# A change to a kernel

A Trainium2 kernel in Tile. Each change is traced through the code before it is run; then its result is given, and at the end why.

## The inputs

From the reference program:

~~~python
kernel_name = 'mk_seq_preln_d2_jaxref_r8_551a5b'
~~~

The reference program's inputs, by name, type and shape:

~~~text
L0_attn_x: float32 [4, 512, 128]
L0_attn_norm_m_w: float32 [128]
L0_attn_in_proj_w: float32 [512, 128]
L0_attn_conv_w: float32 [256, 1, 4]
L0_attn_conv_b: float32 [256]
L0_attn_x_proj_w: float32 [33, 256]
L0_attn_dt_w: float32 [256, 1]
L0_attn_dt_b: float32 [256]
L0_attn_A_log: float32 [256, 16]
L0_attn_D_skip: float32 [256]
L0_attn_out_proj_w: float32 [128, 256]
L0_attn_norm_attn_w: float32 [128]
L0_attn_q_w: float32 [128, 128]
L0_attn_k_w: float32 [64, 128]
L0_attn_v_w: float32 [64, 128]
L0_attn_o_w: float32 [128, 128]
L0_attn_norm_ffn_w: float32 [128]
L0_attn_gate_w: float32 [341, 128]
L0_attn_up_w: float32 [341, 128]
L0_attn_down_w: float32 [128, 341]
L0_ffn_W_fc: float32 [512, 128]
L0_ffn_ln_w: float32 [512]
L0_ffn_ln_b: float32 [512]
L0_ffn_W_proj: float32 [128, 512]
L1_attn_W_in: float32 [128, 512]
L1_attn_conv_w: float32 [4, 1, 256]
L1_attn_conv_b: float32 [256]
L1_attn_W_x: float32 [256, 96]
L1_attn_W_dt: float32 [64, 256]
L1_attn_b_dt: float32 [256]
L1_attn_A_log: float32 [256, 16]
L1_attn_D: float32 [256]
L1_attn_W_out: float32 [256, 128]
L1_ffn_router_w: float32 [128, 8]
L1_ffn_router_b: float32 [8]
L1_ffn_w1: float32 [8, 128, 1024]
L1_ffn_w2: float32 [8, 512, 128]
~~~

## The kernel

This version passes the check below. Parts that the changes do not touch are left out, as marked.

~~~python
import bisect
import math
import re
from contextlib import ExitStack
import concourse.bass as bass
import concourse.tile as tile
from concourse import mybir
from concourse._compat import with_exitstack
F32 = mybir.dt.float32
I32 = mybir.dt.int32
BF16 = mybir.dt.bfloat16
U32 = mybir.dt.uint32
AF = mybir.ActivationFunctionType
ALU = mybir.AluOpType
AX = mybir.AxisListType
PSUM = bass.MemoryType.PSUM
DRAM = bass.MemoryType.DRAM
P = 128
B, T, D = 4, 512, 128
NT = T // P
INNER, NB = 256, 2
NS, KC = 16, 4
DTR1 = 64
HEADS, HD = 4, 32
FFN = 341
FCH = [(0, 128), (128, 128), (256, 85)]
HID, NHC = 512, 4
E, EF = 8, 512
GROUPS = ((0, 1), (2,), (3,))
NR = max(len(g) for g in GROUPS) * NT
NX = NT + E - 1
NG = 2
LATE = 2
SCL, OFF, PROB, NUM = D, D + 1, D + 2, D + 3
XW = D + 4
SCALE = HD ** -0.5
NEG = -1e30
_WIDTHS = [
# ... lines 39 to 47 left out
NV = _at
class Slot:
    def __init__(self, make, ring, bufs):
        self.make, self.ring, self.bufs = make, ring, bufs
        self.real, self.left, self.free, self.placed, self.turn = None, 0, 0.0, False, None
        self.reads, self.writes, self.sums, self.filling = [], [], [], True
class View:
    def __init__(self, slot, shape, box, dims, path=()):
        self.slot, self.shape, self.box, self.dims, self.path = slot, list(shape), box, dims, path
    def to(self, shape, name, *args, **k):
        return View(self.slot, shape, self.box, None, self.path + ((name, args, k),))
# ... lines 59 to 72 left out
    def rearrange(self, pattern, **sizes):
        left, right = (re.findall(r"\(([^)]*)\)|(\S+)", s) for s in pattern.split("->"))
        left, right = ([(a or b).split() for a, b in s] for s in (left, right))
        for names, n in zip(left, self.shape):
            known = math.prod(sizes.get(m, 1) for m in names)
            for m in names:
                sizes.setdefault(m, n // known)
        return self.to([math.prod(sizes[m] for m in names) for names in right], "rearrange", pattern, **sizes)
    def unsqueeze(self, at):
        return self.to(self.shape[:at] + [1] + self.shape[at:], "unsqueeze", at)
    def to_broadcast(self, shape):
        return self.to(shape, "to_broadcast", shape)
    def bitcast(self, dtype):
        return self.to(self.shape, "bitcast", dtype)
    def partition_broadcast(self, n):
        return self.to([n] + self.shape, "partition_broadcast", n)
    def real(self):
        v = self.slot.real
        for name, args, k in self.path:
            v = getattr(v, name)(*args, **k)
        return v
class Op:
    def __init__(self, engine, emit, cost, now):
        self.engine, self.emit, self.cost, self.now = engine, emit, cost, now
        self.deps, self.users, self.slots, self.table, self.bytes = set(), [], [], None, 0
        self.scatter, self.done = None, None
def real(v):
    if isinstance(v, View):
        return v.real()
    if isinstance(v, Op):
        return v.done
    return v
def width(v):
    return math.prod(v.shape[1:])
class Queue:
    def __init__(self, plan, name):
        self.plan, self.name = plan, name
    def __getattr__(self, what):
        return lambda *args, **k: self.plan.call(self.name, what, args, k)
class Plan:
    ENGINES = {
# ... lines 114 to 116 left out
    TABLES = {AF.Exp: "exp", AF.Ln: "exp", AF.Silu: "silu", AF.Gelu: "gelu"}
    SETS = {"exp": "natural_log_exp_and_others", "silu": "silu_and_others", "gelu": "gelu_and_others"}
    SWITCH = 1.35
    SPAN, BUSY = 3.4, 1.3
    def __init__(self, nc, tc):
        self.nc, self.tc, self.ops, self.now, self.made = nc, tc, [], 0.0, {}
        for e in self.ENGINES:
            setattr(self, e, Queue(self, e))
    def tile(self, pool, shape, dtype, tag, name, bufs):
        slot = Slot(lambda: pool.tile(shape, dtype, tag=tag, name=name, bufs=bufs), (pool.name, tag), bufs)
        slot.dtype = dtype
        if tag != "mm":
            slot.turn = self.made[slot.ring] = self.made.get(slot.ring, -1) + 1
        return View(slot, shape, tuple((0, n) for n in shape), list(range(len(shape))))
    def add(self, engine, emit, outs, ins, cost, after=()):
# ... lines 132 to 151 left out
        after = k.pop("after", ())
        out = k["out"] if "out" in k else args[0]
        outs = [v for v in (out, k.get("accum_out")) if isinstance(v, View)]
        rest = [v for v in list(args) + list(k.values()) if isinstance(v, View) and v is not out]
# ... lines 156 to 196 left out
    def order(self):
# ... lines 198 to 200 left out
        for i, op in enumerate(self.ops):
            op.key, op.wait, op.at = (op.now, i), len(op.deps), 0.0
            for d in op.deps:
                d.users.append(op)
# ... lines 205 to 271 left out
    def issue(self):
        table, pool, group = None, None, None
        fixed = {t for e, t in self.ENGINES.items() if e != "gpsimd"}
        with self.tc.manual_schedule(engines=fixed):
            for op in self.order():
                for s in op.slots:
                    if s.real is None:
                        s.real = s.make()
                if op.table and op.table != table:
                    table = op.table
                    self.nc.scalar.preload_act_table_set(self.SETS[table])
                if op.engine != "gpsimd":
                    op.done = op.emit()
                    continue
                if not (op.scatter and pool is not None and pool[-1].scatter == op.scatter):
                    group = pool
                    pool = []
                with ExitStack() as stack:
                    for o in group or ():
                        stack.enter_context(self.tc.issue_after(o.done.ins))
                    op.done = op.emit()
                pool.append(op)
class Net:
    def __init__(self, ctx, tc, a, out):
        self.tc, self.a, self.out = tc, a, out
        self.nc = self.plan = Plan(tc.nc, tc)
        def pool(name, bufs, **k):
            p = ctx.enter_context(tc.tile_pool(name=name, bufs=bufs, **k))
            return lambda shape, dtype, tag, name, bufs=bufs: self.plan.tile(p, shape, dtype, tag, name, bufs)
# ... lines 301 to 311 left out
    def c(self, name, shape, dtype=F32):
        return self.const(shape, dtype, tag=name, name=name)
    def t4(self, name, bufs=2):
        return self.tok([P, NT, D], F32, tag=name, name=name, bufs=bufs)
    def ft(self, name, shape, bufs=2, tag=None):
        return self.feat(shape, F32, tag=tag or name, name=name, bufs=bufs)
    def big(self, name, shape):
        return self.ft(name, shape, tag="big")
    def mm(self, name):
        return self.p_mm([P, T], F32, tag="mm", name=name)
    def mm4(self, name):
        return self.p_mm([P, NT, D], F32, tag="mm", name=name)
    def sm(self, name, shape, bufs=2):
        return self.small(shape, F32, tag=name, name=name, bufs=bufs)
    def vec(self, name):
        at, w = COLS[name]
        return self.vecs[:, at:at + w]
    def load(self, name, shape, view=None):
        t = self.c(f"w_{name}", shape)
        self.nc.sync.dma_start(out=t, in_=self.a[name] if view is None else view)
        return t
    def rows(self, name, chunks):
        w = self.a[name].shape[1]
        return self.load(name, [P, chunks, w], self.a[name].rearrange("(c p) n -> p c n", p=P))
# ... lines 336 to 341 left out
        self.ident = self.c("ident", [P, P])
# ... lines 343 to 377 left out
    def setup_rest(self):
# ... lines 379 to 423 left out
        self.before = self.c("before", [P, P], BF16)
# ... lines 425 to 451 left out
        self.sorted, self.filled = [], []
        for k, rows in enumerate(GROUPS):
            n = len(rows) * NT + E - 1
            d = self.dram([n * P, XW], F32, tag=f"sorted{k}", name=f"sorted{k}", bufs=1)
            for j in range(0, n, NX):
                m = min(NX, n - j)
                self.filled.append(nc.sync.dma_start(
                    out=d[j * P:(j + m) * P, :].rearrange("(j p) d -> p j d", p=P), in_=zero[:, :m, :]
                ))
            self.sorted.append(d)
    def projections(self, layer, win, dtr):
        nc = self.nc
        self.wz.append(self.load(f"z{layer}", [D, INNER], self.a[win][:, INNER:]))
        wx = self.ft("raw_in", [D, INNER], tag="pr", bufs=4)
        nc.sync.dma_start(out=wx, in_=self.a[win][:, :INNER])
        row = self.big("raw_cw", [P, KC, INNER])
        nc.sync.dma_start(
            out=row.rearrange("p k n -> p (k n)"), in_=self.a["cw_rows"][layer].partition_broadcast(P)
        )
        w = self.c(f"taps{layer}", [P, KC, INNER])
        nc.vector.tensor_tensor(w, row, wx.unsqueeze(1).to_broadcast([P, KC, INNER]), ALU.mult)
        self.taps.append(w)
        bc = self.ft("raw_bc", [P, NB, 2 * NS], tag="qT", bufs=1)
# ... lines 475 to 477 left out
        for at in (0, 64, 96):
            nc.gpsimd.tensor_copy(w[:, :, at:at + NS], bc[:, :, 0:NS])
        nc.gpsimd.tensor_copy(w[:, :, 32:32 + NS], bc[:, :, NS:2 * NS])
        self.wbc.append(w)
        down = self.ft("raw_down", [DTR1, INNER], tag="pr", bufs=4)
        up = self.ft("raw_up", [DTR1, INNER], tag="pr", bufs=4)
        nc.sync.dma_start(out=down[:dtr], in_=self.a[f"down{layer}"])
        nc.sync.dma_start(out=up[:dtr], in_=self.a[f"up{layer}"])
        ps = self.mm("step_ps").rearrange("p (c n) -> p c n", c=NB)
        for c in range(NB):
            nc.tensor.matmul(
                ps[:, c, :], lhsT=down[:dtr, c * P:(c + 1) * P], rhs=up[:dtr], start=True, stop=True
            )
        w = self.c(f"step{layer}", [P, NB, INNER])
        nc.scalar.copy(w, ps)
        self.step.append(w)
    def ternary(self, name, raw, shape):
        nc = self.nc
        col = self.c(f"abs_{name}", [P, 1])
        nc.vector.tensor_reduce(
            col, raw, AX.X if len(shape) == 2 else AX.XY, ALU.add, apply_absolute_value=True
        )
        ps = self.mm(f"abs_ps_{name}")
        nc.tensor.matmul(ps[:, 0:1], lhsT=self.ones[:, 0:1].to_broadcast([P, P]), rhs=col, start=True, stop=True)
        thr = self.c(f"thr_{name}", [P, 1])
        nc.vector.tensor_scalar(thr, ps[:, 0:1], 0.5 / (D * HID), 0.5e-6, ALU.mult, ALU.add)
        nthr = self.c(f"nthr_{name}", [P, 1])
        nc.vector.tensor_scalar(nthr, thr, -1.0, None, ALU.mult)
        low = self.big(f"low_{name}", shape)
        nc.vector.tensor_scalar(low, raw, nthr, None, ALU.is_lt)
        w = self.c(f"tern_{name}", shape)
        nc.vector.scalar_tensor_tensor(w, raw, thr, low, ALU.is_gt, ALU.subtract)
        return w
    def load_x(self, b):
        self.rows_x[b] = self.tok([P, NT, XW], F32, tag="x", name=f"x_{b}", bufs=B)
        self.x[b] = self.rows_x[b][:, :, :D]
        self.nc.sync.dma_start(out=self.x[b], in_=self.a["x"][b].rearrange("(t p) d -> p t d", p=P))
    def rstd(self, name, var, eps, r=None):
        nc = self.nc
        r = self.sm("r", [P, NT], bufs=4) if r is None else r
        ve = self.sm("ve", [P, NT], bufs=4)
        nc.gpsimd.tensor_scalar(ve, var, eps, None, ALU.add)
        nc.gpsimd.tensor_tensor(r, ve, self.nhalf, ALU.pow)
        return r
    def moments(self, name, parts):
        nc = self.nc
        mv = self.sm("mv", [P, NT, 2], bufs=4)
        for t, part in enumerate(parts):
            st = self.sm("st", [P, 6], bufs=4)
            nc.vector.bn_stats(st, part)
            nc.vector.bn_aggr(mv[:, t, :], st)
        return mv
    def shifted(self, y, x, mean, r, off=None):
        nc = self.nc
        off = self.sm("nm_r", [P, NT], bufs=4) if off is None else off
        nc.vector.scalar_tensor_tensor(off, mean, -1.0, r, ALU.mult, ALU.mult)
        for t in range(NT):
            nc.scalar.activation(
                y[:, t, :], x[:, t, :], AF.Identity, bias=off[:, t:t + 1], scale=r[:, t:t + 1]
            )
        return y
    def layernorm(self, name, x):
        mv = self.moments(name, [x[:, t, :] for t in range(NT)])
        return self.shifted(self.t4("ln"), x, mv[:, :, 0], self.rstd(name, mv[:, :, 1], 1e-5))
    def two_norms(self, x):
        nc = self.nc
        mv = self.moments("in", [x[:, t, :] for t in range(NT)])
        r = self.rstd("in", mv[:, :, 1], 1e-5)
        ms = self.sm("ms", [P, NT])
        nc.vector.tensor_tensor(ms, r, r, ALU.mult)
        nc.vector.tensor_tensor(ms, ms, mv[:, :, 1], ALU.mult)
        rr = self.rstd("m", ms, 1e-6)
        nc.vector.tensor_tensor(rr, rr, r, ALU.mult)
        y = self.shifted(self.t4("ln"), x, mv[:, :, 0], rr)
        return self.shifted(self.t4("h", bufs=4), x, mv[:, :, 0], r), y
    def rmsnorm(self, name, x):
        nc = self.nc
        ss = self.sm("ss", [P, NT], bufs=4)
        y = self.t4("ln")
        for t in range(NT):
            nc.scalar.activation(y[:, t, :], x[:, t, :], AF.Square, scale=D ** -0.5, accum_out=ss[:, t:t + 1])
        r = self.rstd(name, ss, 1e-6)
        for t in range(NT):
            nc.scalar.activation(y[:, t, :], x[:, t, :], AF.Identity, scale=r[:, t:t + 1])
        return y
    def transposed(self, x, scale=None, to=None):
        nc = self.nc
        ps = self.mm("tp")
        for t in range(NT):
            nc.tensor.transpose(ps[:, t * P:(t + 1) * P], x[:, t, :], self.ident)
        y = self.ft("xT", [P, T]) if to is None else to
        if scale is None:
            nc.scalar.copy(y, ps)
        else:
            nc.scalar.activation(y, ps, AF.Identity, scale=scale)
        return y
    def front(self, b, layer, x, scale=None):
        nc = self.nc
        cb, db = (self.vec(f"{n}{layer}") for n in ("cb", "db"))
        taps, wz, step = self.taps[layer], self.wz[layer], self.step[layer]
        xpad = self.xpad[self.fronts % 2]
        self.fronts += 1
        xT = self.transposed(x, scale, to=xpad[:, KC - 1:])
        yield
        xs = self.ft("xs", [P, NB, T])
        sz = self.ft("sz", [P, NB, T])
        conv, gate, back = [], [], self.backs[self.fronts - 3:self.fronts - 2] if self.fronts > 2 else []
        for c in range(NB):
# ... lines 586 to 591 left out
            conv.append(ps)
            yield
        for c, ps in enumerate(conv):
            nc.scalar.activation(xs[:, c, :], ps, AF.Silu, bias=cb[:, c:c + 1])
        for c in range(NB):
            ps = self.mm("z_ps")
            nc.tensor.matmul(ps, lhsT=wz[:, c * P:(c + 1) * P], rhs=xT, start=True, stop=True)
            gate.append(ps)
        for c, ps in enumerate(gate):
            nc.scalar.activation(sz[:, c, :], ps, AF.Silu)
        yield
        ps = self.mm("bc_ps")
        for c in range(NB):
            nc.tensor.matmul(
                ps, lhsT=self.wbc[layer][:, c, :], rhs=xs[:, c, :], start=(c == 0), stop=(c == NB - 1)
            )
        crow = self.ft("crow", [P, T], tag="f", bufs=2)
        nc.scalar.copy(crow[32:32 + NS, :], ps[32:32 + NS, :])
        cd = self.dram([NS, T], F32, tag="cd", name="cd")
        nc.sync.dma_start(out=cd, in_=crow[32:32 + NS, :])
        parts = self.feat([P, T], BF16, tag="parts", name="parts")
        rest = self.ft("rest", [P, T], tag="f", bufs=2)
        nc.scalar.copy(parts, ps)
        nc.vector.tensor_tensor(rest[64:, :], ps[64:, :], parts[64:, :], ALU.subtract)
        nc.vector.tensor_copy(parts[64:, :], rest[64:, :])
        nc.vector.tensor_tensor(parts[96:, :], rest[96:, :], parts[96:, :], ALU.subtract)
        yield
        delta = self.ft("delta", [P, NB, T])
        du = self.ft("du", [P, NB, T])
        v, e = du, self.ft("sp_e", [P, NB, T], bufs=1)
        for c in range(NB):
            ps = self.mm("dl_ps")
            for i in range(NB):
                nc.tensor.matmul(
                    ps, lhsT=step[:, i, c * P:(c + 1) * P], rhs=xs[:, i, :],
                    start=(i == 0), stop=(i == NB - 1),
                )
            nc.scalar.activation(v[:, c, :], ps, AF.Identity, bias=db[:, c:c + 1])
            nc.scalar.activation(e[:, c, :], ps, AF.Abs, bias=db[:, c:c + 1])
        yield
        nc.scalar.activation(e, e, AF.Exp, scale=-1.0)
        nc.scalar.activation(delta, e, AF.Ln, bias=1.0)
        nc.vector.scalar_tensor_tensor(v, v, 0.0, e, ALU.max, ALU.add)
        nc.gpsimd.tensor_tensor(delta, delta, e, ALU.subtract)
        nc.vector.scalar_tensor_tensor(e, e, -0.5, e, ALU.mult, ALU.mult)
        nc.vector.scalar_tensor_tensor(delta, delta, 0.0, e, ALU.min, ALU.max)
        nc.gpsimd.tensor_tensor(delta, v, delta, ALU.add)
        nc.gpsimd.tensor_tensor(du, delta, xs, ALU.mult)
        yield
        self.m[b] = xs, sz, delta, du, parts, cd
    def scan_states(self, b, layer):
        nc = self.nc
        xs, sz, delta, du, parts, cd = self.m[b]
        skip, neg_a = self.skip[layer], self.neg_a[layer]
        jobs = [(c, n) for c in range(NB) for n in range(0, NS, NG)]
        fed = {}
        added = layer == 0 or b < 2
        def feed(k):
            c, n = jobs[k]
            b_n = []
            for i in range(NG):
                t = self.p_b([P, T], F32, tag="b_n", name="b_n")
                nc.tensor.matmul(
                    t, lhsT=self.sel[:, n + i:n + i + 1].to_broadcast([P, P]), rhs=parts,
                    start=True, stop=True,
                )
                b_n.append(t)
            da = self.decay[k % 3]
            for i in range(NG):
                nc.scalar.activation(
                    da[:, i, 1:], delta[:, c, 1:], AF.Exp,
                    scale=neg_a[:, c * NS + n + i:c * NS + n + i + 1],
                )
            rep = self.scan([P, NG, T], F32, tag="rep", name="rep", bufs=3)
# ... lines 666 to 670 left out
        def drain(k):
            c, n = jobs[k]
            if n == 0:
                y[c] = self.p_y([P, T], F32, tag="y", name="y")
                nc.tensor.matmul(y[c], lhsT=skip[:, c, :], rhs=xs[:, c, :], start=True, stop=False)
            hs = done[k]
            for i in range(1 if added else NG):
                last = n + NG == NS and (added or i == NG - 1)
                nc.tensor.matmul(y[c], lhsT=self.ident, rhs=hs[:, i, :], start=False, stop=last)
            if n + NG == NS:
                nc.vector.tensor_tensor(xs[:, c, :], sz[:, c, :], y[c], ALU.mult)
        y, done = {}, {}
        feed(0)
        for k, (c, n) in enumerate(jobs):
            if k + 1 < len(jobs):
                feed(k + 1)
            b_n, da, rep = fed.pop(k)
            hs = self.scan([P, NG, T], F32, tag="hs", name="hs", bufs=4)
            for i, t in enumerate(b_n):
                nc.vector.tensor_tensor(t, t, du[:, c, :], ALU.mult)
                nc.vector.tensor_tensor_scan(hs[:, i, :], da[:, i, :], t, 0.0, ALU.mult, ALU.add)
            by = nc.vector if b + layer == B and k >= len(jobs) - LATE else nc.gpsimd
            by.tensor_tensor(hs, hs, rep, ALU.mult)
            if added:
                nc.gpsimd.tensor_tensor(hs[:, 0, :], hs[:, 0, :], hs[:, 1, :], ALU.add)
            done[k] = hs
            drain(k)
            yield
    def back(self, b, layer):
        nc = self.nc
        xs = self.m[b][0]
        wout = self.wout0 if layer == 0 else self.wout1
        po = self.mm4("out_ps")
        for t in range(NT):
            for c in range(NB):
                nc.tensor.matmul(
                    po[:, t, :], lhsT=xs[:, c, t * P:(t + 1) * P], rhs=wout[:, c, :],
                    start=(c == 0), stop=(c == NB - 1),
                )
        return po
    def front0(self, b):
        self.h[b], x = self.two_norms(self.x[b])
        yield
        yield from self.front(b, 0, x, self.vec("norm_m"))
    def scan0(self, b):
        yield from self.scan_states(b, 0)
    def back0(self, b):
        h = self.h[b]
        self.backs.append(self.nc.vector.tensor_tensor(h, h, self.back(b, 0), ALU.add))
    def attention(self, b):
        nc = self.nc
        h = self.h[b]
        x = self.rmsnorm("a", h)
        xT = self.transposed(x, self.vec("norm_a"))
        qT = self.ft("qT", [P, T], bufs=1)
        ps = self.mm("q_ps")
        nc.tensor.matmul(ps, lhsT=self.wq, rhs=xT, start=True, stop=True)
        nc.scalar.mul(qT, ps, SCALE)
        kT = self.ft("kT", [P, T], bufs=1)
        ps = self.mm("k_ps")
        nc.tensor.matmul(ps, lhsT=self.wk.rearrange("p h d -> p (h d)"), rhs=xT, start=True, stop=True)
        nc.scalar.copy(kT, ps)
        v = self.v
        ps = self.mm4("v_ps")
        for t in range(NT):
            nc.tensor.matmul(
                ps[:, t, :2 * HD], lhsT=xT[:, t * P:(t + 1) * P], rhs=self.wv, start=True, stop=True
            )
        nc.scalar.copy(v[:, :, :, :HD], ps[:, :, :2 * HD].rearrange("p t (g d) -> p t g d", g=2))
        yield
        o = self.ft("o", [P, NT, D], bufs=1)
        turned = []
        for tiles in ((0, 1), (2,), (3,)):
            for hd in range(HEADS):
                hp, g = slice(hd * HD, (hd + 1) * HD), hd // 2
                at = [0, 1][:len(tiles)]
                ps = self.mm("s_ps")
                pr = self.ft("pr", [P, T], bufs=4)
                nm = self.sm("nm", [P, 2], bufs=4)
                last = turned[-3:-2]
                for n, i in enumerate(tiles):
                    nk, k0 = (i + 1) * P, at[n] * P
                    nc.tensor.matmul(
                        ps[:, k0:k0 + nk], lhsT=qT[hp, i * P:nk], rhs=kT[hp, :nk], start=True, stop=False,
                        after=last,
                    )
                    nc.tensor.matmul(
                        ps[:, k0 + i * P:k0 + nk], lhsT=self.ident_b, rhs=self.causal, start=False, stop=True
                    )
                for n, i in enumerate(tiles):
                    nk, k0 = (i + 1) * P, at[n] * P
                    nc.vector.tensor_reduce(nm[:, n:n + 1], ps[:, k0:k0 + nk], AX.X, ALU.max, negate=True)
                    nc.scalar.activation(pr[:, k0:k0 + nk], ps[:, k0:k0 + nk], AF.Exp, bias=nm[:, n:n + 1])
                blocks = at[-1] + tiles[-1] + 1
                tp = self.mm("tp")
                for j in range(blocks):
                    last = nc.tensor.transpose(tp[:, j * P:(j + 1) * P], pr[:, j * P:(j + 1) * P], self.ident)
                turned.append(last)
                pT = self.ft("pT", [P, T], bufs=4)
                nc.scalar.copy(pT[:, :blocks * P], tp[:, :blocks * P])
                w = HD + 1
                for n, i in enumerate(tiles):
                    for j in range(i + 1):
                        nc.tensor.matmul(
                            tp[:, n * w:(n + 1) * w], lhsT=pT[:, (at[n] + j) * P:(at[n] + j + 1) * P],
                            rhs=v[:, j, g, :], start=(j == 0), stop=(j == i),
                        )
                m = len(tiles)
                po = tp[:, :m * w].rearrange("p (n w) -> p n w", w=w)
                rs = self.sm("rs", [P, 2, 1], bufs=4)
                nc.vector.reciprocal(rs[:, :m, :], po[:, :, HD:])
                nc.vector.tensor_tensor(
                    o[:, tiles[0]:tiles[0] + m, hp], po[:, :, :HD],
                    rs[:, :m, :].to_broadcast([P, m, HD]), ALU.mult,
                )
                yield
        oT = self.transposed(o)
        ps = self.mm4("oproj_ps")
        for t in range(NT):
            nc.tensor.matmul(
                ps[:, t, :], lhsT=oT[:, t * P:(t + 1) * P], rhs=self.wo, start=True, stop=True
            )
        nc.vector.tensor_tensor(h, h, ps, ALU.add)
    def ffn(self, b):
        nc = self.nc
        h = self.h[b]
        xT = self.transposed(self.rmsnorm("f", h), self.vec("norm_f"))
        hT = self.big("hT", [P, len(FCH), T])
        for i, (f0, fn) in enumerate(FCH):
            pg = self.mm("gate_ps")
            nc.tensor.matmul(pg[:fn, :], lhsT=self.wg[:, f0:f0 + fn], rhs=xT, start=True, stop=True)
            pu = self.mm("up_ps")
            nc.tensor.matmul(pu[:fn, :], lhsT=self.wu[:, f0:f0 + fn], rhs=xT, start=True, stop=True)
            sg = self.ft("sg", [P, T], bufs=1)
            nc.scalar.activation(sg[:fn, :], pg[:fn, :], AF.Silu)
            nc.vector.tensor_tensor(hT[:fn, i, :], sg[:fn, :], pu[:fn, :], ALU.mult)
        yield
        ps = self.mm4("down_ps")
        for t in range(NT):
            for i, (f0, fn) in enumerate(FCH):
                nc.tensor.matmul(
                    ps[:, t, :], lhsT=hT[:fn, i, t * P:(t + 1) * P], rhs=self.wd[:fn, i, :],
                    start=(i == 0), stop=(i == len(FCH) - 1),
                )
        nc.vector.tensor_tensor(h, h, ps, ALU.add)
        nc.gpsimd.tensor_tensor(self.x[b], self.x[b], h, ALU.add)
        yield
    def bitffn(self, b):
        nc = self.nc
        xT = self.transposed(self.layernorm("b", self.x[b]))
        g = self.big("gelu", [P, NT, HID])
        for t in range(NT):
            ps = self.mm("fc_ps")
            nc.tensor.matmul(ps, lhsT=xT[:, t * P:(t + 1) * P], rhs=self.wfc, start=True, stop=True)
            nc.scalar.activation(g[:, t, :], ps, AF.Gelu)
        yield
        mv = self.moments("h", [g[:, t, :] for t in range(NT)])
        r = self.rstd("h", mv[:, :, 1], 1e-5)
        self.shifted(g, g, mv[:, :, 0], r)
        gT = self.big("geluT", [P, NHC, T])
        lw, lb = self.vec("lnw"), self.vec("lnb")
        for c in range(NHC):
            tp = self.mm("tp")
            for t in range(NT):
                nc.tensor.transpose(tp[:, t * P:(t + 1) * P], g[:, t, c * P:(c + 1) * P], self.ident)
            nc.scalar.activation(
                gT[:, c, :], tp, AF.Identity, scale=lw[:, c:c + 1], bias=lb[:, c:c + 1]
            )
            yield
        ps = self.mm4("proj_ps")
        for t in range(NT):
            for c in range(NHC):
                nc.tensor.matmul(
                    ps[:, t, :], lhsT=gT[:, c, t * P:(t + 1) * P], rhs=self.wpr[:, c, :],
                    start=(c == 0), stop=(c == NHC - 1),
                )
        nc.vector.tensor_tensor(self.x[b], self.x[b], ps, ALU.add)
    def front1(self, b):
        x = self.layernorm("s", self.x[b])
        yield
        yield from self.front(b, 1, x)
    def scan1(self, b):
        yield from self.scan_states(b, 1)
    def back1(self, b):
        x = self.x[b]
        self.backs.append(self.nc.vector.tensor_tensor(x, x, self.back(b, 1), ALU.add))
    def route(self, b):
        nc = self.nc
        group, n = next((g, g.index(b)) for g in GROUPS if b in g)
        nr, ts = len(group) * NT, slice(n * NT, (n + 1) * NT)
        if n == 0:
            self.choice = (
                self.sm("hot", [P, NR, E], bufs=1)[:, :nr],
                self.small([P, NR, E], BF16, tag="hot_b", name="hot_b", bufs=1)[:, :nr],
            )
        hot, hb = (t[:, ts] for t in self.choice)
        x, row = self.x[b], self.rows_x[b]
        mv = self.moments("e", [x[:, t, :] for t in range(NT)])
        r = self.rstd("e", mv[:, :, 1], 1e-5, row[:, :, SCL])
        ln = self.shifted(self.t4("ln"), x, mv[:, :, 0], r, row[:, :, OFF])
        xT = self.transposed(ln)
        ps = self.mm4("router_ps")
        for t in range(NT):
            nc.tensor.matmul(
                ps[:, t, :E], lhsT=xT[:, t * P:(t + 1) * P], rhs=self.wr, start=True, stop=True
            )
        lg = self.sm("lg", [P, NT, E])
        nc.vector.tensor_tensor(lg, ps[:, :, :E], self.br.unsqueeze(1).to_broadcast([P, NT, E]), ALU.add)
        mx = self.sm("mx", [P, NT])
        nc.vector.tensor_reduce(mx, lg, AX.X, ALU.max)
        mxb = mx.unsqueeze(2).to_broadcast([P, NT, E])
        first = self.sm("first", [P, NT, E])
        nc.vector.tensor_tensor(first, lg, mxb, ALU.is_equal)
        nc.vector.tensor_tensor(first, first, self.index, ALU.mult)
        at = self.sm("at", [P, NT])
        nc.vector.tensor_reduce(at, first, AX.X, ALU.min)
        nc.vector.tensor_tensor(hot, self.index, at.unsqueeze(2).to_broadcast([P, NT, E]), ALU.is_equal)
        self.chosen = nc.vector.tensor_copy(hb, hot)
        nc.vector.tensor_tensor(lg, lg, mxb, ALU.subtract)
        nc.scalar.activation(lg, lg, AF.Exp)
        sum_e = self.sm("sum_e", [P, NT])
        nc.vector.tensor_reduce(sum_e, lg, AX.X, ALU.add)
        nc.vector.reciprocal(row[:, :, PROB], sum_e)
    def sort(self, group):
        nc = self.nc
        hot, hb = self.choice
        nr = len(group) * NT
        rk = self.mm("rank_ps")[:, :nr * E].rearrange("p (t e) -> p t e", e=E)
        nc.tensor.matmul(rk, lhsT=self.before, rhs=hb, start=True, stop=False)
        for s in range(1, nr):
            nc.tensor.matmul(
                rk[:, s:, :], lhsT=self.ones_b.to_broadcast([P, P]), rhs=hb[:, :nr - s, :], start=False, stop=(s == nr - 1)
            )
        ct = self.mm("count_ps")[:, :E]
        for t in range(nr):
            nc.tensor.matmul(ct, lhsT=self.ones_b.to_broadcast([P, P]), rhs=hb[:, t, :], start=(t == 0), stop=(t == nr - 1), after=[self.chosen])
        wide = lambda i, j: self.sm("wide", [P, NR * E], bufs=1)[:, :i * j].rearrange("p (i j) -> p i j", i=i)
        over = wide(E, nr)
        nc.vector.tensor_tensor(
            over, ct.unsqueeze(2).to_broadcast([P, E, nr]), self.steps_k[:, :, :nr], ALU.is_gt
        )
        tiles = self.sm("tiles", [P, E])
        nc.vector.tensor_reduce(tiles, over, AX.X, ALU.add)
        end = self.sm("end", [P, E])
        nc.vector.tensor_tensor_scan(end, self.ones[:, :E], tiles, 0.0, ALU.mult, ALU.add)
        far = self.sm("far", [P, E])
        nc.vector.tensor_tensor(far, end, tiles, ALU.subtract)
        nc.vector.scalar_tensor_tensor(far, far, -1.0, self.index[:, 0, :], ALU.add, ALU.subtract)
        at = wide(nr, E)
        nc.vector.tensor_scalar(at, rk, float(P), None, ALU.is_ge)
        nc.vector.tensor_tensor(at, at, far.unsqueeze(1).to_broadcast([P, nr, E]), ALU.mult)
        nc.vector.tensor_tensor(at, at, self.index[:, 0:1, :].to_broadcast([P, nr, E]), ALU.add)
        nc.vector.scalar_tensor_tensor(at, at, float(P), rk, ALU.mult, ALU.add)
        nc.vector.tensor_tensor(at, at, hot, ALU.mult)
        pos = self.sm("pos", [P, NR], bufs=1)[:, :nr]
        nc.vector.tensor_reduce(pos, at, AX.X, ALU.add)
        posi = self.small([P, NR], I32, tag="pos_i", name="pos_i")[:, :nr]
        nc.vector.tensor_scalar(posi, pos, float(E * P), None, ALU.add)
        past = wide(nr, E)
        nc.vector.tensor_tensor(
            past, end.unsqueeze(1).to_broadcast([P, nr, E]), self.slot[:, :nr, :], ALU.is_le
        )
        own = self.sm("own", [P, NR], bufs=1)[:, :nr]
        nc.vector.tensor_reduce(own, past, AX.X, ALU.add)
        nc.vector.tensor_scalar(own, own, float(E - 1), None, ALU.min)
# ... lines 936 to 944 left out
    def scatter(self, to, index, rows, others, after=(), name="", **k):
        def emit():
            put = self.plan.nc.gpsimd.indirect_dma_start(
                out=real(to), out_offset=bass.IndirectOffsetOnAxis(ap=real(index).bitcast(U32), axis=0),
                in_=real(rows), in_offset=None, **k,
            )
            for other in others:
                if other.done is not None:
                    self.tc.declare_no_dep(put.ins, other.done.ins, reason="every token has a place of its own")
            return put
        op = self.plan.add("gpsimd", emit, [], [index, rows], 1.3, after)
        op.scatter = name
        others.append(op)
    def weights(self, j, own, home="pT", home2="pr"):
        nc = self.nc
        sync = self.plan.nc.sync
        e, after = None, []
# ... lines 962 to 965 left out
        def fetch(part, name, at):
            n = part.shape[1]
            def emit():
                of = self.a[name][bass.ds(e.done, 1) if e else slice(j, j + 1)].rearrange("o p n -> (o p) n")
                return sync.dma_start(out=real(part), in_=of[:, at:at + n])
            nc.add("sync", emit, [part], [], 0.45, after).bytes = 4 * P * n
# ... lines 972 to 982 left out
    def ahead(self):
        self.early = []
        for home in (("sz", "qT"), ("delta", "kT"), ("du", "sg"), ("xs", "f"), ("big", "f"), ("big", "o")):
            self.early.append(self.weights(len(self.early), None, *home))
            yield
    def experts(self, group):
# ... lines 989 to 993 left out
        def fetch(xg, j):
            get = real_nc.sync.dma_start(out=real(xg), in_=real(srt[j * P:(j + 1) * P, :]))
            for put in puts:
                self.tc.add_manual_dep(
                    get.ins, put.done.ins.name,
                    mybir.DependencyInfo(mybir.DependencyClass.Sync, mybir.DependencyReason.DATA),
                )
            return get
# ... lines 1002 to 1015 left out
        def down(j, w, sa, xg):
# ... lines 1017 to 1023 left out
            nc.vector.scalar_tensor_tensor(
                yj, ps[:, :D], xg[:, PROB:PROB + 1], xg[:, :D], ALU.mult, ALU.add
            )
            self.scatter(
                self.flat, xg[:, NUM:], yj, self.stored, name="out", bounds_check=B * T - 1, oob_is_err=False
            )
        ahead, last = load(0), None
        for j in range(nx):
            w, xj, xg = ahead
            pa = self.mm4("a_ps")
            for f in range(EF // P):
                nc.tensor.matmul(
                    pa[:, f, :], lhsT=w[0][:, f * P:(f + 1) * P], rhs=xj, start=True, stop=True
                )
            sa = self.ft("sa", [P, EF // P, P], bufs=2)
            nc.scalar.activation(sa, pa, AF.Silu)
            pg = self.mm4("g_ps")
            for f in range(EF // P):
                nc.tensor.matmul(
                    pg[:, f, :], lhsT=w[1][:, f * P:(f + 1) * P], rhs=xj, start=True, stop=True
                )
            nc.vector.tensor_tensor(sa, sa, pg, ALU.mult)
            if last is not None:
                down(j - 1, *last)
            last = w, sa, xg
            if j + 1 < nx:
                ahead = load(j + 1)
            yield
        down(nx - 1, *last)
    def first(self, b):
        self.back0(b)
        yield from self.attention(b)
    def dense(self, b):
        yield from self.ffn(b)
        yield from self.bitffn(b)
    def second(self, b):
        self.back1(b)
        self.route(b)
        yield
    def run(self):
        self.h, self.m = [None] * B, [None] * B
        self.fronts, self.backs, self.stored = 0, [], []
        self.plan.now = -2.0
        self.setup()
        for _ in self.front0(0):
            pass
        stages = [(0.0, 0.5, self.setup_rest())]
        for b in range(B):
            stages += [(b, 0.9, self.scan0(b)), (B + b, 0.9, self.scan1(b))]
            if b > 0:
                stages.append((b - 0.99, 0.4, self.front0(b)))
            stages.append((b + 1, 0.95, self.first(b)))
            stages.append((b + 2, 0.95, self.dense(b)))
            stages.append((b + 3.01, 0.4, self.front1(b)))
            stages.append((b + B + 1, 0.1, self.second(b)))
        stages.append((2 * B - 0.7, 0.5, self.ahead()))
        for group in GROUPS:
            at = group[-1] + B + 1
            stages.append((at + 0.02, 0.01, self.sort(group)))
            stages.append((at + 0.3, 0.06 * NX, self.experts(group)))
        collect(self.plan, stages)
        self.plan.issue()
def steps(g):
    return {
        "scan0": 16, "scan1": 16, "front0": 8, "front1": 8, "first": 15, "dense": 8, "second": 1,
        "sort": 1, "experts": NX, "setup_rest": 5, "ahead": 6,
    }[g.__name__]
def collect(plan, stages):
    due = [[at, long / steps(g), g] for at, long, g in stages]
    while due:
        s = min(due, key=lambda s: s[0])
        plan.now = s[0]
        s[0] += s[1]
        if next(s[2], s) is s:
            due.remove(s)
@with_exitstack
def tile_net(ctx: ExitStack, tc: tile.TileContext, a, out):
    Net(ctx, tc, a, out).run()
def _layout(i):
# ... lines 1103 to 1105 left out
    def col(v):
        v = v.reshape(-1, P, *v.shape[1:])
        return np.swapaxes(v, 0, 1).reshape(P, -1)
    vecs = {
        "norm_m": col(g[l0 + "norm_m_w"]), "norm_a": col(g[l0 + "norm_attn_w"]),
        "norm_f": col(g[l0 + "norm_ffn_w"]),
        "cb0": col(g[l0 + "conv_b"]), "db0": col(g[l0 + "dt_b"]), "al0": col(g[l0 + "A_log"]),
        "ds0": col(g[l0 + "D_skip"]), "lnw": col(g[f0 + "ln_w"]), "lnb": col(g[f0 + "ln_b"]),
# ... lines 1114 to 1132 left out
def kernel(**inputs):
# ... lines 1134 to 1137 left out
    a = {
        k[3:]: nc.dram_tensor(k, v.shape, mybir.dt.from_np(v.dtype), kind="ExternalInput").ap()
        for k, v in arrays.items()
    }
    out = nc.dram_tensor("out", (B, T, D), F32, kind="ExternalOutput").ap()
# ... lines 1143 to 1147 left out
~~~

## The check

Each version is built for the chip and then run in the instruction-level simulator with its race detector on. The run must end, and the outputs must be finite and agree with the reference within bounds. A version can fail by a data race, a semaphore race, a deadlock, NaN or inf, wrong values, a read of memory that it has not written, or a refusal by the build. The simulator fills memory that was never written with NaN and refuses most reads of bytes that still belong to an earlier tile. Tile gives a tile its slot at its first write; tiles of one tag take their slots in the order in which the code first writes them, while other ready work may be reordered; a deadlock over slots is found when the kernel is built.

## Change 1, to the kernel above

~~~diff
--- before.py
+++ after.py
@@ -512,14 +512,14 @@
         self.rows_x[b] = self.tok([P, NT, XW], F32, tag="x", name=f"x_{b}", bufs=B)
         self.x[b] = self.rows_x[b][:, :, :D]
         self.nc.sync.dma_start(out=self.x[b], in_=self.a["x"][b].rearrange("(t p) d -> p t d", p=P))
-    def rstd(self, name, var, eps, r=None):
+    def rstd(self, var, eps, r=None, scale=1.0):
         nc = self.nc
         r = self.sm("r", [P, NT], bufs=4) if r is None else r
         ve = self.sm("ve", [P, NT], bufs=4)
-        nc.gpsimd.tensor_scalar(ve, var, eps, None, ALU.add)
+        nc.gpsimd.tensor_scalar(ve, var, scale, eps, ALU.mult, ALU.add)
         nc.gpsimd.tensor_tensor(r, ve, self.nhalf, ALU.pow)
         return r
-    def moments(self, name, parts):
+    def moments(self, parts):
         nc = self.nc
         mv = self.sm("mv", [P, NT, 2], bufs=4)
         for t, part in enumerate(parts):
@@ -527,36 +527,42 @@
             nc.vector.bn_stats(st, part)
             nc.vector.bn_aggr(mv[:, t, :], st)
         return mv
-    def shifted(self, y, x, mean, r, off=None):
+    def less(self, mean, scale=-1.0):
+        nm = self.sm("nmean", [P, NT], bufs=4)
+        self.nc.gpsimd.tensor_scalar(nm, mean, scale, None, ALU.mult)
+        return nm
+    def shifted(self, y, x, nmean, r, off=None):
         nc = self.nc
         off = self.sm("nm_r", [P, NT], bufs=4) if off is None else off
-        nc.vector.scalar_tensor_tensor(off, mean, -1.0, r, ALU.mult, ALU.mult)
+        nc.gpsimd.tensor_tensor(off, nmean, r, ALU.mult)
         for t in range(NT):
             nc.scalar.activation(
                 y[:, t, :], x[:, t, :], AF.Identity, bias=off[:, t:t + 1], scale=r[:, t:t + 1]
             )
         return y
-    def layernorm(self, name, x):
-        mv = self.moments(name, [x[:, t, :] for t in range(NT)])
-        return self.shifted(self.t4("ln"), x, mv[:, :, 0], self.rstd(name, mv[:, :, 1], 1e-5))
+    def layernorm(self, x):
+        mv = self.moments([x[:, t, :] for t in range(NT)])
+        nm = self.less(mv[:, :, 0])
+        return self.shifted(self.t4("ln"), x, nm, self.rstd(mv[:, :, 1], 1e-5))
     def two_norms(self, x):
         nc = self.nc
-        mv = self.moments("in", [x[:, t, :] for t in range(NT)])
-        r = self.rstd("in", mv[:, :, 1], 1e-5)
+        mv = self.moments([x[:, t, :] for t in range(NT)])
+        nm = self.less(mv[:, :, 0])
+        r = self.rstd(mv[:, :, 1], 1e-5)
         ms = self.sm("ms", [P, NT])
-        nc.vector.tensor_tensor(ms, r, r, ALU.mult)
-        nc.vector.tensor_tensor(ms, ms, mv[:, :, 1], ALU.mult)
-        rr = self.rstd("m", ms, 1e-6)
-        nc.vector.tensor_tensor(rr, rr, r, ALU.mult)
-        y = self.shifted(self.t4("ln"), x, mv[:, :, 0], rr)
-        return self.shifted(self.t4("h", bufs=4), x, mv[:, :, 0], r), y
-    def rmsnorm(self, name, x):
+        nc.gpsimd.tensor_tensor(ms, r, r, ALU.mult)
+        nc.gpsimd.tensor_tensor(ms, ms, mv[:, :, 1], ALU.mult)
+        rr = self.rstd(ms, 1e-6)
+        nc.gpsimd.tensor_tensor(rr, rr, r, ALU.mult)
+        y = self.shifted(self.t4("ln"), x, nm, rr)
+        return self.shifted(self.t4("h", bufs=4), x, nm, r), y
+    def rmsnorm(self, x):
         nc = self.nc
         ss = self.sm("ss", [P, NT], bufs=4)
         y = self.t4("ln")
         for t in range(NT):
             nc.scalar.activation(y[:, t, :], x[:, t, :], AF.Square, scale=D ** -0.5, accum_out=ss[:, t:t + 1])
-        r = self.rstd(name, ss, 1e-6)
+        r = self.rstd(ss, 1e-6)
         for t in range(NT):
             nc.scalar.activation(y[:, t, :], x[:, t, :], AF.Identity, scale=r[:, t:t + 1])
         return y
@@ -613,7 +619,7 @@
         rest = self.ft("rest", [P, T], tag="f", bufs=2)
         nc.scalar.copy(parts, ps)
         nc.vector.tensor_tensor(rest[64:, :], ps[64:, :], parts[64:, :], ALU.subtract)
-        nc.vector.tensor_copy(parts[64:, :], rest[64:, :])
+        nc.scalar.copy(parts[64:, :], rest[64:, :])
         nc.vector.tensor_tensor(parts[96:, :], rest[96:, :], parts[96:, :], ALU.subtract)
         yield
         delta = self.ft("delta", [P, NB, T])
@@ -626,16 +632,16 @@
                     ps, lhsT=step[:, i, c * P:(c + 1) * P], rhs=xs[:, i, :],
                     start=(i == 0), stop=(i == NB - 1),
                 )
-            nc.scalar.activation(v[:, c, :], ps, AF.Identity, bias=db[:, c:c + 1])
+            nc.scalar.activation(v[:, c, :], ps, AF.Relu, bias=db[:, c:c + 1])
             nc.scalar.activation(e[:, c, :], ps, AF.Abs, bias=db[:, c:c + 1])
         yield
         nc.scalar.activation(e, e, AF.Exp, scale=-1.0)
         nc.scalar.activation(delta, e, AF.Ln, bias=1.0)
-        nc.vector.scalar_tensor_tensor(v, v, 0.0, e, ALU.max, ALU.add)
-        nc.gpsimd.tensor_tensor(delta, delta, e, ALU.subtract)
-        nc.vector.scalar_tensor_tensor(e, e, -0.5, e, ALU.mult, ALU.mult)
-        nc.vector.scalar_tensor_tensor(delta, delta, 0.0, e, ALU.min, ALU.max)
-        nc.gpsimd.tensor_tensor(delta, v, delta, ALU.add)
+        nc.gpsimd.tensor_tensor(v, v, e, ALU.add)
+        nc.gpsimd.tensor_tensor(delta, e, delta, ALU.subtract)
+        nc.scalar.activation(e, e, AF.Square, scale=0.5 ** 0.5)
+        nc.vector.scalar_tensor_tensor(delta, delta, 0.0, e, ALU.max, ALU.min)
+        nc.gpsimd.tensor_tensor(delta, v, delta, ALU.subtract)
         nc.gpsimd.tensor_tensor(du, delta, xs, ALU.mult)
         yield
         self.m[b] = xs, sz, delta, du, parts, cd
@@ -720,7 +726,7 @@
     def attention(self, b):
         nc = self.nc
         h = self.h[b]
-        x = self.rmsnorm("a", h)
+        x = self.rmsnorm(h)
         xT = self.transposed(x, self.vec("norm_a"))
         qT = self.ft("qT", [P, T], bufs=1)
         ps = self.mm("q_ps")
@@ -740,16 +746,17 @@
         yield
         o = self.ft("o", [P, NT, D], bufs=1)
         turned = []
-        for tiles in ((0, 1), (2,), (3,)):
-            for hd in range(HEADS):
-                hp, g = slice(hd * HD, (hd + 1) * HD), hd // 2
-                at = [0, 1][:len(tiles)]
+        for i in range(NT):
+            nk, w = (i + 1) * P, HD + 1
+            many = HEADS // (1, 2, 4, 4)[i]
+            weights = []
+            for h0 in range(0, HEADS, many):
                 ps = self.mm("s_ps")
                 pr = self.ft("pr", [P, T], bufs=4)
-                nm = self.sm("nm", [P, 2], bufs=4)
+                nm = self.sm("nm", [P, HEADS], bufs=4)[:, :many]
                 last = turned[-3:-2]
-                for n, i in enumerate(tiles):
-                    nk, k0 = (i + 1) * P, at[n] * P
+                for n in range(many):
+                    hp, k0 = slice((h0 + n) * HD, (h0 + n + 1) * HD), n * nk
                     nc.tensor.matmul(
                         ps[:, k0:k0 + nk], lhsT=qT[hp, i * P:nk], rhs=kT[hp, :nk], start=True, stop=False,
                         after=last,
@@ -757,33 +764,36 @@
                     nc.tensor.matmul(
                         ps[:, k0 + i * P:k0 + nk], lhsT=self.ident_b, rhs=self.causal, start=False, stop=True
                     )
-                for n, i in enumerate(tiles):
-                    nk, k0 = (i + 1) * P, at[n] * P
-                    nc.vector.tensor_reduce(nm[:, n:n + 1], ps[:, k0:k0 + nk], AX.X, ALU.max, negate=True)
-                    nc.scalar.activation(pr[:, k0:k0 + nk], ps[:, k0:k0 + nk], AF.Exp, bias=nm[:, n:n + 1])
-                blocks = at[-1] + tiles[-1] + 1
+                m = many * nk
+                nc.vector.tensor_reduce(
+                    nm, ps[:, :m].rearrange("p (n k) -> p n k", n=many), AX.X, ALU.max, negate=True
+                )
+                for n in range(many):
+                    ks = slice(n * nk, (n + 1) * nk)
+                    nc.scalar.activation(pr[:, ks], ps[:, ks], AF.Exp, bias=nm[:, n:n + 1])
                 tp = self.mm("tp")
-                for j in range(blocks):
-                    last = nc.tensor.transpose(tp[:, j * P:(j + 1) * P], pr[:, j * P:(j + 1) * P], self.ident)
+                for j in range(0, m, P):
+                    last = nc.tensor.transpose(tp[:, j:j + P], pr[:, j:j + P], self.ident)
                 turned.append(last)
                 pT = self.ft("pT", [P, T], bufs=4)
-                nc.scalar.copy(pT[:, :blocks * P], tp[:, :blocks * P])
-                w = HD + 1
-                for n, i in enumerate(tiles):
-                    for j in range(i + 1):
-                        nc.tensor.matmul(
-                            tp[:, n * w:(n + 1) * w], lhsT=pT[:, (at[n] + j) * P:(at[n] + j + 1) * P],
-                            rhs=v[:, j, g, :], start=(j == 0), stop=(j == i),
-                        )
-                m = len(tiles)
-                po = tp[:, :m * w].rearrange("p (n w) -> p n w", w=w)
-                rs = self.sm("rs", [P, 2, 1], bufs=4)
-                nc.vector.reciprocal(rs[:, :m, :], po[:, :, HD:])
-                nc.vector.tensor_tensor(
-                    o[:, tiles[0]:tiles[0] + m, hp], po[:, :, :HD],
-                    rs[:, :m, :].to_broadcast([P, m, HD]), ALU.mult,
-                )
-                yield
+                nc.scalar.copy(pT[:, :m], tp[:, :m])
+                weights += [pT[:, n * nk:(n + 1) * nk] for n in range(many)]
+                if h0 + many < HEADS:
+                    yield
+            for hd in range(HEADS):
+                for j in range(i + 1):
+                    nc.tensor.matmul(
+                        tp[:, hd * w:(hd + 1) * w], lhsT=weights[hd][:, j * P:(j + 1) * P],
+                        rhs=v[:, j, hd // 2, :], start=(j == 0), stop=(j == i),
+                    )
+            po = tp[:, :HEADS * w].rearrange("p (n w) -> p n w", w=w)
+            rs = self.sm("rs", [P, HEADS, 1], bufs=4)
+            nc.vector.reciprocal(rs, po[:, :, HD:])
+            nc.vector.tensor_tensor(
+                o[:, i, :].rearrange("p (n d) -> p n d", n=HEADS), po[:, :, :HD],
+                rs.to_broadcast([P, HEADS, HD]), ALU.mult,
+            )
+            yield
         oT = self.transposed(o)
         ps = self.mm4("oproj_ps")
         for t in range(NT):
@@ -794,7 +804,7 @@
     def ffn(self, b):
         nc = self.nc
         h = self.h[b]
-        xT = self.transposed(self.rmsnorm("f", h), self.vec("norm_f"))
+        xT = self.transposed(self.rmsnorm(h), self.vec("norm_f"))
         hT = self.big("hT", [P, len(FCH), T])
         for i, (f0, fn) in enumerate(FCH):
             pg = self.mm("gate_ps")
@@ -817,17 +827,20 @@
         yield
     def bitffn(self, b):
         nc = self.nc
-        xT = self.transposed(self.layernorm("b", self.x[b]))
+        xT = self.transposed(self.layernorm(self.x[b]))
         g = self.big("gelu", [P, NT, HID])
+        sums = self.sm("ss", [P, NT], bufs=4)
         for t in range(NT):
             ps = self.mm("fc_ps")
             nc.tensor.matmul(ps, lhsT=xT[:, t * P:(t + 1) * P], rhs=self.wfc, start=True, stop=True)
-            nc.scalar.activation(g[:, t, :], ps, AF.Gelu)
-        yield
-        mv = self.moments("h", [g[:, t, :] for t in range(NT)])
-        r = self.rstd("h", mv[:, :, 1], 1e-5)
-        self.shifted(g, g, mv[:, :, 0], r)
+            nc.scalar.activation(g[:, t, :], ps, AF.Gelu, accum_out=sums[:, t:t + 1])
+        yield
         gT = self.big("geluT", [P, NHC, T])
+        nm = self.less(sums, -1.0 / HID)
+        ss = self.sm("ss", [P, NT], bufs=4)
+        for t in range(NT):
+            nc.scalar.activation(gT[:, t, :], g[:, t, :], AF.Square, bias=nm[:, t:t + 1], accum_out=ss[:, t:t + 1])
+        self.shifted(g, g, nm, self.rstd(ss, 1e-5, scale=1.0 / HID))
         lw, lb = self.vec("lnw"), self.vec("lnb")
         for c in range(NHC):
             tp = self.mm("tp")
@@ -846,7 +859,7 @@
                 )
         nc.vector.tensor_tensor(self.x[b], self.x[b], ps, ALU.add)
     def front1(self, b):
-        x = self.layernorm("s", self.x[b])
+        x = self.layernorm(self.x[b])
         yield
         yield from self.front(b, 1, x)
     def scan1(self, b):
@@ -865,9 +878,10 @@
             )
         hot, hb = (t[:, ts] for t in self.choice)
         x, row = self.x[b], self.rows_x[b]
-        mv = self.moments("e", [x[:, t, :] for t in range(NT)])
-        r = self.rstd("e", mv[:, :, 1], 1e-5, row[:, :, SCL])
-        ln = self.shifted(self.t4("ln"), x, mv[:, :, 0], r, row[:, :, OFF])
+        mv = self.moments([x[:, t, :] for t in range(NT)])
+        nm = self.less(mv[:, :, 0])
+        r = self.rstd(mv[:, :, 1], 1e-5, row[:, :, SCL])
+        ln = self.shifted(self.t4("ln"), x, nm, r, row[:, :, OFF])
         xT = self.transposed(ln)
         ps = self.mm4("router_ps")
         for t in range(NT):
@@ -1085,7 +1099,7 @@
         self.plan.issue()
 def steps(g):
     return {
-        "scan0": 16, "scan1": 16, "front0": 8, "front1": 8, "first": 15, "dense": 8, "second": 1,
+        "scan0": 16, "scan1": 16, "front0": 8, "front1": 8, "first": 14, "dense": 8, "second": 1,
         "sort": 1, "experts": NX, "setup_rest": 5, "ahead": 6,
     }[g.__name__]
 def collect(plan, stages):
~~~

### Trace

1. The hunks, in order.
- `rstd`: drops `name`; `ve = var*scale + eps` on GpSimd; tags "r", "ve".
- `less`: new tag "nmean" [128,4], bufs 4; `shifted` forms `off` on GpSimd from the negated mean; `two_norms` moves three products to GpSimd.
- `front`: the bf16 copy `parts[64:]` moves to ScalarE.
- `front`: softplus rewritten with Relu, Square and swapped signs; `v`, `e`, `delta`.
- `attention`: loop over query tile `i`, `many` heads per "s_ps" bank; "nm" [128,4], "rs" [128,4,1]; "pT" tiles kept in `weights`; output groups in the last `tp`.
- `ffn`, `front1`, `route`: new signatures.
- `bitffn`: mean and variance through `accum_out` into tag "ss"; `gT` allocated earlier as scratch.
- `steps`: "first" 15 to 14.

2. Norm helpers. Old: `off = mean * -1.0 * r`. New: `nm = mean * -1.0`, `off = nm * r`, the same value. With `scale=1.0`, `ve` is `var + eps`. In `route`, `self.rstd(mv[:, :, 1], 1e-5, row[:, :, SCL])` still binds the third argument to `r`. The new GpSimd operands (`mv`, `ms`, `rr`, `nm`, `off`, `sums`, `row` among them) are SBUF tiles. Every printed caller uses the new signatures; `setup` and `setup_rest` are partly left out. In `two_norms` one "nmean" tile serves both `shifted` calls and is written by `less` first.

3. Softplus. With z = ps + db, e = exp(-|z|), L = ln(1+e). Old: v = max(z,0) + e; delta = max(min(L - e, 0), -e²/2); result v + delta. New: v = relu(z) + e; delta = e - L; `Square` with scale √0.5 gives e²/2; `ALU.max, ALU.min` gives min(max(e - L, 0), e²/2), the negative of the old clamp; `delta = v - delta`. Identical. The in-place Square overwrites `e` after two GpSimd reads on the same tile, a dependency that Tile tracks; `add` and `call` are partly left out. The Trainium skill, page "ScalarE: Activation LUTs", lists relu among the cheap functions present in every table set; for Square's set membership it does not say. The copy `parts[64:, :]` keeps partitions 64 to 127 on both sides, fp32 in and bf16 out in SBUF.

4. `bitffn`. `sums[:, t]` receives the sum of Gelu over 512 columns; `nm = -sums/512`. `Square` with `bias=nm` yields (g - mean)², summed into `ss`; `ve = ss/512 + 1e-5`. `gT[:, t, :]` is 512 wide (T) and `g[:, t, :]` 512 wide (HID), NHC = NT = 4, so shapes agree. All four `gT[:, c, :]` are rewritten by the later activations before "proj_ps" reads them. Can the ring "big" (bufs 2) hold it? `g` and `gT` were live together already, since transposes read `g` while `gT` fills. Both `yield` positions are unchanged and `gT` stays in the same segment, so the ring order across rows is as before. "ss" has four slots; `sums` lives across one yield and is freed by `less`.

5. Attention counts. `many` = 4, 2, 1, 1 for i = 0..3; `nk` = 128, 256, 384, 512; `m` = 512, 512, 384, 512, all within [128,512]. Head groups: 1, 2, 4, 4, giving 11 yields, plus one after the projections: 12. The constant says 14 and the old one 15 for 13 yields; both exceed the count by 2, and `collect` only uses it for spacing. `weights` holds at most four "pT" tiles, with `bufs=4`; they fit, and their readers follow in the same code path. At i = 1, `weights` = pT0[0:256], pT0[256:512], pT1[0:256], pT1[256:512], heads 0 to 3 in order.

6. Value matmuls. `tp[:, hd*33:(hd+1)*33]` spans columns 0 to 131 of one bank. Does head 1's `start=True` spoil head 0? The Trainium skill, page "PSUM — Partial Sum Buffer", states that a first matmul clears the written-bits of the bank and leaves the data, and that matmuls start and complete in program order. Head 0's group ends at `j == i` before head 1 begins in the code; whether `order` (partly left out) keeps that sequence cannot be read. The lhsT operand `weights[hd]` uses all 128 partitions, so these writes share one row tile. The last `pT` copy reads `tp[:, :m]` before these overwrite it. `rs` and `o[:, i, :]` are fully written: 4 × 32 = 128 columns.

7. Score matmuls. Now `hp = slice((h0 + n) * HD, (h0 + n + 1) * HD)` varies with `n` inside one `ps`. Before, `hp` was fixed per `ps`: both tiles of (0,1) used one head. At i = 0, h0 = 0:
- n = 0: lhsT `qT[0:32, 0:128]`, out `ps[:, 0:128]`, then the causal matmul on `ps[:, 0:128]`.
- n = 1: lhsT `qT[32:64, 0:128]`, out `ps[:, 128:256]`.
- n = 2: partitions 64:96, out `ps[:, 256:384]`.
- n = 3: partitions 96:128, out `ps[:, 384:512]`.
`ps` is [128,512] fp32, 2048 bytes per partition, one bank, all four quadrants written each time. At i = 1, heads 0 and 1 (row tiles 0, 32) share one bank, heads 2 and 3 another. At i = 2, 3 each head has a bank of its own.

8. Are those writes ordered? The operand's start partition selects the row tile, so four row tiles (0, 32, 64, 96) write one bank. The PSUM page of the Trainium skill says different row tiles may not access one bank at the same time, that software must synchronise them, and that such a pair of one tiling mode raises a collision in one bank × quadrant. Tile gives two TensorE instructions queue order only. The columns are disjoint, so no data dependency joins head n to head n+1. `after=last` names a transpose of an earlier group (`turned[-3:-2]`, empty for the first two groups), not a neighbour in this bank. One full-height matmul with `self.ident_b` sits between two heads in program order, but it carries no semaphore wait, and in-order start and completion does not exclude overlap in time. The old code had the pairing of a 32-row matmul with the full-height causal one; the pairing of two distinct 32-row tiles in one bank is new, and no printed line separates them.

9. Written-bits in that bank. Head 1's `start=True` clears the bits after head 0's causal add; head 0's data stays and is only read by `tensor_reduce` and Exp. Values would be right if the sequence holds. The rearranged read `ps[:, :m]` covers only written columns: 512, 512, 384, 512.

10. Weighing. The arithmetic of steps 2 to 6 is equivalent, slot rings fit, and SBUF growth is about 128 bytes per partition. The one open finding is steps 7 and 8: TensorE writes from different row tiles into one PSUM bank without a wait, met at i = 0 of row 0's attention on every schedule. A refusal at build or a slot deadlock from the shifted step spacing is possible but not shown by any printed line. The intervening causal matmul and the omitted parts of `call` leave room for a pass. The forecast is a PSUM bank conflict reported as a data race.

Verdict before the run: it fails with a data race (chance of passing: 36 in 100).

### Result

The version failed with a data race.

~~~text
PsumBankConflict: PSUM bank conflict (core 0): PE WRITE(s_ps_940) and the earlier PE WRITE(s_ps_940) both use PSUM bank 1, partitions 0-31, and nothing orders them: the earlier instruction is PE instruction #182 and engine PE is only synchronized with PE instructions through #173. PSUM collision: two Tensor Engine matmuls from different row tiles (stationary operands at SBUF partitions 0 and 32, tiling mode 32x128) write the same PSUM bank quadrant (partitions 0-127 and 0-127) without ordering. The PE array runs different row tiles of one tiling mode concurrently; on trn2 this is NRT error 1004 (PSUM_COLLISION) at 4 or more fp32 columns per matmul and silently wrong sums at 1-2 columns.
Prior Instruction I-941 :  PE Matmult wait:S[Activation_49]>=115 out=[dt.float32@s_ps_940_set:[[512, 128], [1, 128]]] in=[dt.float32@kT_931_set:[[512, 32], [1, 128]], dt.float32@qT_921_set:[[512, 32], [1, 128]]] start_tensor_calc=True stop_tensor_calc=False tile_size=(32, 128) tile_position=(0, 0) 
Current Instruction I-947 :  PE Matmult out=[dt.float32@s_ps_940_set+128:[[512, 128], [1, 128]]] in=[dt.float32@kT_931_set+16384:[[512, 32], [1, 128]], dt.float32@qT_921_set+16384:[[512, 32], [1, 128]]] start_tensor_calc=True stop_tensor_calc=False tile_size=(32, 128) tile_position=(32, 0) 
~~~

## Trying a fix

Step 8 found this. `s_ps_940` is the `s_ps` bank of i = 0: I-941 is head 0 at position (0, 0), I-947 head 1 at (32, 0) and 128 columns on, and PE is synchronized only through #173, short of #182. Heads sharing a bank at i = 1 have the same slip; one bank per head mends both.

~~~diff
--- before.py
+++ after.py
@@ -752,24 +752,20 @@
             weights = []
             for h0 in range(0, HEADS, many):
-                ps = self.mm("s_ps")
                 pr = self.ft("pr", [P, T], bufs=4)
                 nm = self.sm("nm", [P, HEADS], bufs=4)[:, :many]
                 last = turned[-3:-2]
                 for n in range(many):
-                    hp, k0 = slice((h0 + n) * HD, (h0 + n + 1) * HD), n * nk
+                    hp, ks = slice((h0 + n) * HD, (h0 + n + 1) * HD), slice(n * nk, (n + 1) * nk)
+                    ps = self.mm("s_ps")
                     nc.tensor.matmul(
-                        ps[:, k0:k0 + nk], lhsT=qT[hp, i * P:nk], rhs=kT[hp, :nk], start=True, stop=False,
+                        ps[:, :nk], lhsT=qT[hp, i * P:nk], rhs=kT[hp, :nk], start=True, stop=False,
                         after=last,
                     )
                     nc.tensor.matmul(
-                        ps[:, k0 + i * P:k0 + nk], lhsT=self.ident_b, rhs=self.causal, start=False, stop=True
+                        ps[:, i * P:nk], lhsT=self.ident_b, rhs=self.causal, start=False, stop=True
                     )
+                    nc.vector.tensor_reduce(nm[:, n:n + 1], ps[:, :nk], AX.X, ALU.max, negate=True)
+                    nc.scalar.activation(pr[:, ks], ps[:, :nk], AF.Exp, bias=nm[:, n:n + 1])
                 m = many * nk
-                nc.vector.tensor_reduce(
-                    nm, ps[:, :m].rearrange("p (n k) -> p n k", n=many), AX.X, ALU.max, negate=True
-                )
-                for n in range(many):
-                    ks = slice(n * nk, (n + 1) * nk)
-                    nc.scalar.activation(pr[:, ks], ps[:, ks], AF.Exp, bias=nm[:, n:n + 1])
                 tp = self.mm("tp")
                 for j in range(0, m, P):
~~~

Each score bank now sees one 32-row tile, and a slot is reused only after its readers; the packing of `pr`, transposes and outputs stays. Score tiles per row rise from 11 to 16 in tag "mm", whose buffer count is left out, but each is read without waiting for another head. A slot deadlock, or a later fault in the rewritten norms, softplus or value matmuls that this race hid, is the remaining risk. Chance of passing: 77 in 100.

The patched version passed the check.

The run confirms that one `s_ps` tile per head removes the conflict, and the check found no deadlock or second fault behind it; the patched version was not run on a chip. The patch cures the fault and adds no explicit wait between heads of one group, although a head may have to wait for a free "mm" slot, whose count is left out. It gives up the shared score bank and the single `tensor_reduce` over several heads at i = 0 and 1; the packed `pr`, transposes and joint output tile stay.

## Why change 1 failed

The rule that decides the case comes from the message and from the page that step 8 cites: different row tiles of one tiling mode may not write the same PSUM bank quadrant at the same time, and software must synchronise them. For the detector, disjoint columns, queue order and a causal matmul in between supply no such order.

The original kernel's score matmuls were protected because `hp` was fixed for each `ps`, so query tiles 0 and 1 shared a bank under one row tile.

On a trn2 chip (not run) an overlap at 128 columns raises error 1004; whether these two matmuls overlap there is not shown.

The trace in hindsight. The forecast was right. Steps 7 and 8 decided it. One count in step 8 is false: `turned[-3:-2]` is empty for the first three groups, not two, because a list of two entries still gives an empty slice. The verdict does not depend on it. The result settles the doubt of step 10: for the detector neither the causal matmul nor the omitted parts of `call` order the two heads, and the build neither refused nor deadlocked. The patched version keeps the lines of steps 2 to 4 and the value matmuls of step 6, and its outputs agree with the reference within the check's bounds, though no run tested those hunks alone. Steps 2, 3 and 6 flagged left-out lines (`setup`, `add`, `call`, `order`) without resting the verdict on them. The trace named no second fault, and none showed.

To carry over. When a change packs several matmul outputs into one PSUM tile, check whether the start partition of their operands varies within that tile: matmuls from different row tiles of one tiling mode that would write the same PSUM bank quadrant need separate banks, or a wait or an explicit drain between them, and disjoint columns and queue order do not suffice.
